# A change to a kernel

A Trainium2 kernel in raw Bass. Each change is traced through the code before it is run; then its result is given, and at the end why.

## The inputs

From the reference program:

~~~python
kernel_name = 'mk_decoder_preln_d1_seqx_r4_3bfc90'
~~~

The reference program's inputs, by name, type and shape:

~~~text
x: float32 [8, 256, 256]
ctx_1024: float32 [8, 256, 256]
L0_attn_in_proj_w: float32 [1160, 256]
L0_attn_conv_w: float32 [640, 4]
L0_attn_conv_b: float32 [640]
L0_attn_dt_bias: float32 [8]
L0_attn_A_log: float32 [8]
L0_attn_D: float32 [8]
L0_attn_ssm_norm_w: float32 [512]
L0_attn_out_proj_w: float32 [256, 512]
L0_attn_rms_w: float32 [256]
L0_attn_fc1_w: float32 [2048, 256]
L0_attn_fc2_w: float32 [256, 1024]
L0_xattn_igate_w: float32 [4, 768]
L0_xattn_igate_b: float32 [4]
L0_xattn_fgate_w: float32 [4, 768]
L0_xattn_fgate_b: float32 [4]
L0_xattn_out_w: float32 [256]
L0_ffn_w_gate: float32 [704, 256]
L0_ffn_w_up: float32 [704, 256]
L0_ffn_w_down: float32 [256, 704]
~~~

## The kernel

This version passes the check below. Parts that the changes do not touch are left out, as marked.

~~~python
from contextlib import ExitStack
import concourse.bass as bass
from concourse import mybir
F32 = mybir.dt.float32
I32 = mybir.dt.int32
BF16 = mybir.dt.bfloat16
ALU = mybir.AluOpType
ACT = mybir.ActivationFunctionType
AX = mybir.AxisListType
P = 128
B, S, D = 8, 256, 256
C = S // P
T = B * C
KD = D // P
DI = 2 * D
NH, HD, NS = 8, 64, 64
CONV = 4
NCH = (DI + 2 * NS) // P
DIN = 2 * DI + 2 * NS + NH
HM = 4 * D
KM = HM // P
XH, XD = 4, 64
FF = 704
KF = -(-FF // P)
GU_ROWS = 2 * FF // P
FFN_W = GU_ROWS * D + KD * FF
QB = 16
LN_EPS = 1e-5
GRID = 1.5 * 2.0 ** 22
SHRINK = 1.0 - 2.0 ** -22
MASKED = -1e30
LEAD = 8
COUNTS = {
# ... lines 34 to 47 left out
def row(buf, i):
    return buf[:, bass.ds(i, 1), :].rearrange("p o c -> p (o c)")
def inner(ap, n):
    return ap.unsqueeze(len(ap.shape)).to_broadcast([*ap.shape, n])
def middle(ap, n):
    return ap.unsqueeze(1).to_broadcast([ap.shape[0], n, ap.shape[1]])
def carry(eng, m):
    eng.sem_inc(m.carried, 1)
def depth_of(stages):
    return max(lag for _, lag in stages)
def step(units, stages, s):
    for stage, lag in stages:
        if 0 <= s - lag < units:
            stage(s - lag, (s - lag) % 2)
# ... lines 62 to 77 left out
def pipelines(eng, units, stages, next_units, next_stages, begin, overlap):
    depth = depth_of(stages) if stages else 0
    if stages:
        for s in range(depth):
            step(units, stages, s)
        steady(eng, units, stages, depth, min(units, begin))
        for s in range(min(units, begin), begin):
            step(units, stages, s)
    for s in range(overlap):
        step(units, stages, begin + s)
        step(next_units, next_stages, s)
    steady(eng, next_units, next_stages, overlap, next_units)
    for s in range(next_units, next_units + overlap):
        step(next_units, next_stages, s)
# ... lines 92 to 107 left out
def build(nc, a, out, stop=None):
    ctx = ExitStack()
    with ctx:
        scope = [ctx]
        def sb(name, shape, dt=F32):
            return scope[-1].enter_context(nc.sbuf_tensor(name, shape, dt))
        def plain(names):
            return {n: ctx.enter_context(nc.semaphore(n)) for n in names.split()}
# ... lines 116 to 119 left out
        ps = ctx.enter_context(nc.psum_tensor("ps", [P, 8, 512], F32))
# ... lines 121 to 164 left out
        def allot_mamba(m):
# ... lines 166 to 172 left out
            m.decay_from_start = sb("decay_from_start", [P, T, NH])
        phase(allot_mamba, (project,), (time_steps,), (scan_and_mlp,), (gates,))
        phase(mixer_and_ffn)
def constants(pool, m, filled, selected):
# ... lines 177 to 186 left out
    def diagonal(t):
        return pool.affine_select(out=t, in_=t, pattern=[[-1, P]], compare_op=ALU.not_equal, fill=1.0,
                                  base=0, channel_multiplier=1)
# ... lines 190 to 200 left out
def project(m):
# ... lines 202 to 210 left out
    PAD = CONV - 1
# ... lines 212 to 219 left out
    ORDER = [4, 0, 1, 2, 3]
    TAPS = [(m.conv_w, "conv_w"), (m.conv_b, "conv_b"), (m.head_c, "head_c")]
    m.LATER = [(m.norm_w, "norm_w"), (m.rms_w, "rms_w"), (m.w_out, "w_out"), (m.w_fc1, "w_fc1"),
               (m.gate_w, "gate_w"), (m.gate_b, "gate_b"), (m.out_w, "out_w")]
    with nc.Block() as block:
        @block.sync
        def _(sp):
            src = m.a["x"].rearrange("(t p) d -> p t d", p=P)
            def load_x(b, p):
                sp.wait_ge(x_in[p], LEAD + 8 * b - 8 * p)
                here = bass.ds(C * b, C)
                sp.dma_start(m.x_res[:, here, :], src[:, here, :]).then_inc(x_in[p], 16)
            pipeline(sp, B, [(load_x, 0)])
            for dst, name in m.LATER:
                sp.dma_start(dst[:], m.a[name]).then_inc(m.later_in, 16)
# ... lines 235 to 287 left out
        def _(pool):
            constants(pool, m, t["filled"], t["selected"])
            def rstds(b, p):
                pool.wait_ge(s["ln_mv"], LEAD + b + 1)
                carry(pool, m)
                pool.tensor_scalar(ve[:, p, :], mv[:, p, :, 1], LN_EPS, None, ALU.add).then_inc(s["ln_ve"], 1)
                pool.wait_ge(s["ln_ve"], LEAD + b + 1)
                pool.tensor_tensor(rstd[:, p, :], ve[:, p, :], m.minus_half[:, 0:C], ALU.pow).then_inc(s["ln_rstd"], 1)
            pipeline(pool, B, [(rstds, 0)])
        @block.tensor
        def _(pe):
            for count in m.to_raise:
                pe.sem_inc(count, LEAD)
            def turn_u(b, p):
                pe.wait_ge(s["u_ready"], LEAD + b + 1)
                pe.wait_ge(s["uT_ready"], LEAD + b)
                for k in range(KD):
                    for c in range(C):
                        last = pe.transpose(bank[0][:, k * S + c * P:k * S + (c + 1) * P],
                                            u_st[:, p, c, k * P:(k + 1) * P], m.ident[:])
                last.then_inc(s["u_read"], 1)
            def channels(b, p):
                pe.wait_ge(t["w_in_in"], 16 * KD)
                pe.wait_ge(s["uT_ready"], LEAD + b + 1)
                for k, ch in enumerate(ORDER):
                    n, r = NCH * b + k, (NCH * p + k) % 2
                    pe.wait_ge(s["xpad_ready"], LEAD + n - 1)
                    w0 = DI + ch * P
                    for kk in range(KD):
                        last = pe.matmul(bank[1 + r][:, 0:S], w_in[:, kk, w0:w0 + P], uT[:, p, kk, :],
                                         start=(kk == 0), stop=(kk == KD - 1))
                    last.then_inc(s["xbc_ps"], 1)
            def rows(b, p):
                pe.wait_ge(s["dt_saved"], LEAD + b)
                for c in range(C):
                    pe.wait_ge(s["z_saved"], LEAD + C * b + c - 1)
                    for kk in range(KD):
                        here, first, final = uT[:, p, kk, c * P:(c + 1) * P], kk == 0, kk == KD - 1
                        last_dt = pe.matmul(bank[7][:, c * NH:(c + 1) * NH], here, w_in[:, kk, DIN - NH:DIN],
                                            start=first, stop=final)
                        last = pe.matmul(bank[3 + c][:], here, w_in[:, kk, 0:DI], start=first, stop=final)
                    last.then_inc(s["z_ps"], 1)
                last_dt.then_inc(s["dt_ps"], 1)
            def score(b, p):
                pe.wait_ge(s["silu_ready"], LEAD + NCH * b + 1)
                pe.wait_ge(s["g_saved"], LEAD + b)
                pe.matmul(bank[6][:, 0:S], bF[:, p, 0:P], cF[:, p, :], start=True, stop=True)
                pe.matmul(bank[6][:, S:S + P], bF[:, p, P:S], cF[:, p, P:S], start=True,
                          stop=True).then_inc(s["g_ps"], 1)
            def turn_x(c):
                def stage(b, p):
                    n = C * b + c
                    pe.wait_ge(s["silu_ready"], LEAD + NCH * b + NCH)
                    pe.wait_ge(s["xs_saved"], LEAD + n)
                    for k in range(DI // P):
                        last = pe.transpose(bank[5][:, k * P:(k + 1) * P], xF[:, p, k, c * P:(c + 1) * P], m.ident[:])
                    last.then_inc(s["xsT_ps"], 1)
                return stage
            pe.wait_ge(t["selected"], 1)
            pipeline(pe, B, [(channels, 2), (score, 3), (rows, 2), (turn_x(0), 3), (turn_u, 1), (turn_x(1), 3)])
        @block.scalar
        def _(act):
# ... lines 350 to 355 left out
            def turned(b, p):
                act.wait_ge(s["u_read"], LEAD + b + 1)
                act.wait_ge(s["z_ps"], LEAD + C * (b - 1))
                act.activation(uT[:, p, :, :].rearrange("p k t -> p (k t)"), bank[0][:], ACT.Copy)\
                   .then_inc(s["uT_ready"], 1)
# ... lines 361 to 364 left out
            def pad(k):
# ... lines 366 to 370 left out
                return stage
            def silu(k):
                def stage(b, p):
                    act.wait_ge(s["conv_ready"], LEAD + NCH * b + k + 1)
                    ch = ORDER[k]
                    if k == 0:
                        act.wait_ge(s["g_ps"], LEAD + b - 1)
                        act.activation(bF[:, p, :], conv[0:NS, p, k, :], ACT.Silu, bias=m.conv_b[0:NS, ch:ch + 1])
                        act.activation(cF[:, p, :], conv[NS:P, p, k, :], ACT.Silu,
                                       bias=m.conv_b[NS:P, ch:ch + 1]).then_inc(s["silu_ready"], 1)
                    else:
                        if k == 1:
                            act.wait_ge(s["xsT_ps"], LEAD + C * (b - 1))
                        act.activation(xF[:, p, ch, :], conv[:, p, k, :], ACT.Silu,
                                       bias=m.conv_b[:, ch:ch + 1]).then_inc(s["silu_ready"], 1)
                return stage
# ... lines 387 to 392 left out
            def save_x(c):
# ... lines 394 to 397 left out
                return stage
            both = [stage for k in range(NCH) for stage in ((pad(k), 2), (silu(k), 3))]
            pipeline(act, B, [*both, (gate(0), 2), (gate(1), 2), (save_x(0), 3), (turned, 1), (save_x(1), 3),
                              (keep, 1)])
def time_steps(m):
    nc, sb, bank = m.nc, m.sb, m.bank
    W = T * NH
    flat = lambda t: t[:].rearrange("p t h -> p (t h)")
    neg_a = sb("neg_a", [P, NH])
    work = [sb(f"sp{k}", [P, W]) for k in range(4)]
    s = m.plain("ts_dve ts_act ts_pe")
    with nc.Block() as block:
        @block.vector
        def _(dve):
            steps = softplus_steps(dve, s["ts_dve"], s["ts_act"], flat(m.dt), flat(m.dt_raw), work, 1.0)
            dve.wait_ge(s["ts_act"], 2)
            dve.tensor_scalar(neg_a[:], neg_a[:], -1.0, None, ALU.mult).then_inc(s["ts_dve"], 1)
            dve.wait_ge(s["ts_dve"], steps + 1)
            dve.tensor_tensor(m.da[:], m.dt[:], middle(neg_a[:], T), ALU.mult).then_inc(s["ts_dve"], 1)
            m.da_at = steps + 2
        @block.tensor
        def _(pe):
            pe.wait_ge(s["ts_dve"], m.da_at)
            pe.matmul(bank[0][:, 0:W], m.gt[:], flat(m.da), start=True, stop=True)
            pe.matmul(bank[1][:, 0:W], m.le[:], flat(m.da), start=True, stop=True).then_inc(s["ts_pe"], 1)
        @block.scalar
        def _(act):
            act.wait_ge(s["ts_dve"], 1)
            act.activation(work[1][:], work[0][:], ACT.Exp, scale=-1.0).then_inc(s["ts_act"], 1)
            act.activation(neg_a[:], m.head_c[:, 1, :], ACT.Exp).then_inc(s["ts_act"], 1)
            act.wait_ge(s["ts_pe"], 1)
            act.activation(flat(m.decay_to_end), bank[0][:, 0:W], ACT.Exp)
            act.activation(flat(m.decay_from_start), bank[1][:, 0:W], ACT.Exp)
def softplus_steps(dve, done, exp_done, out, x, work, sign, before=0):
    absx, e, s2, acc = (w[:] for w in work)
    n = 0
    def step(ins):
        nonlocal n
        n += 1
        ins.then_inc(done, 1)
        dve.wait_ge(done, before + n)
    step(dve.scalar_tensor_tensor(absx, x, -1.0, x, ALU.mult, ALU.max))
    dve.wait_ge(exp_done, 1)
    step(dve.tensor_scalar(s2, e, 2.0, None, ALU.add))
    step(dve.reciprocal(acc, s2))
    step(dve.tensor_tensor(e, e, acc, ALU.mult))
    step(dve.tensor_tensor(s2, e, e, ALU.mult))
    TERMS = 8
    step(dve.tensor_scalar(acc, s2, 1.0 / (2 * TERMS + 1), None, ALU.mult))
    for k in range(TERMS - 1, 0, -1):
        step(dve.scalar_tensor_tensor(acc, acc, 1.0 / (2 * k + 1), s2, ALU.add, ALU.mult))
    step(dve.scalar_tensor_tensor(acc, acc, 1.0, e, ALU.add, ALU.mult))
    step(dve.tensor_scalar(absx, x, sign, 0.0, ALU.mult, ALU.max))
    step(dve.scalar_tensor_tensor(out, acc, 2.0, absx, ALU.mult, ALU.add))
    if sign < 0:
        step(dve.tensor_scalar(out, out, -1.0, None, ALU.mult))
    return n
class Quantiser:
    def __init__(self, dve, done, name, sb, width, lifted=None):
        self.dve, self.done, self.lifted = dve, done, lifted
        self.nb = width // QB
        self.lift = 0.0 if lifted is None else GRID
        self.v = sb(f"{name}_v", [P, width])
        self.g = sb(f"{name}_g", [P, width])
        self.amax = sb(f"{name}_amax", [P, self.nb])
        self.scale = sb(f"{name}_scale", [P, self.nb])
        self.inv = sb(f"{name}_inv", [P, self.nb])
    STEPS = 9
    STEPS_AWAY = 8
    def step(self, k, unit, x):
        dve, done = self.dve, self.done
        away = self.lifted is not None
        blocks = lambda t: t.rearrange("p (n q) -> p n q", q=QB)
        v, g, amax, scale, inv = self.v[:], self.g[:], self.amax[:], self.scale[:], self.inv[:]
        base = LEAD + (self.STEPS_AWAY if away else self.STEPS) * unit
        if away and k == 5:
            return
        if k > 0 and not (away and k == 6):
            dve.wait_ge(done, base + (k if k <= 5 or not away else k - 1))
        if k == 0:
            dve.tensor_reduce(amax, blocks(x), AX.X, ALU.max, apply_absolute_value=True).then_inc(done, 1)
        elif k == 1:
            dve.tensor_scalar(scale, amax, 1.0 / 6.0, 1e-12, ALU.mult, ALU.max).then_inc(done, 1)
        elif k == 2:
            dve.reciprocal(inv, scale).then_inc(done, 1)
        elif k == 3:
            dve.scalar_tensor_tensor(blocks(v), inner(inv, QB), SHRINK, blocks(x), ALU.mult, ALU.mult).then_inc(done, 1)
        elif k == 4:
            dve.tensor_scalar(g.bitcast(I32), v.bitcast(I32), 0x7F800000, None, ALU.bitwise_and).then_inc(done, 1)
        elif k == 5:
            dve.tensor_scalar(g, g, 1.0, GRID, ALU.max, ALU.mult).then_inc(done, 1)
        elif k == 6:
            if away:
                dve.wait_ge(self.lifted, LEAD + unit + 1)
            dve.scalar_tensor_tensor(v, g, self.lift, v, ALU.add, ALU.add).then_inc(done, 1)
        elif k == 7:
            dve.scalar_tensor_tensor(v, g, self.lift, v, ALU.add, ALU.subtract).then_inc(done, 1)
        else:
            dve.scalar_tensor_tensor(blocks(x), blocks(v), -1.0, inner(scale, QB), ALU.mult, ALU.mult).then_inc(done, 1)
def scan_and_mlp(m):
    nc, sb, bank = m.nc, m.sb, m.bank
    ramp = sb("ramp", [P, C, NH, P])
    E = sb("E", [P, 2, C, NH * P])
    dtx = sb("dtx", [P, 2, C, DI])
    edtx = sb("edtx", [P, 2, DI])
    g01 = sb("g01", [P, 2, P])
    dx = sb("dx", [P, C, DI])
    yg = sb("yg", [P, 2, C, DI])
    ygT = sb("ygT", [P, C, DI])
    xn = sb("xn", [P, C, D])
    junk2 = sb("junk2", [P, D], BF16)
    ms = sb("ms", [P, 2, C])
    rs = sb("rs", [P, 2, C])
    ms2 = sb("ms2", [P, 2, C])
    rs2 = sb("rs2", [P, 2, C])
    s = m.counts["scan"]
    t = m.plain("weights_scaled")
    heads = lambda ap: ap.rearrange("p (h c) -> p h c", h=NH)
    over_z = carver(m.zs[:].rearrange("p t e -> p (t e)"))
    over_x = carver(m.xs[:].rearrange("p t e -> p (t e)"))
    PAIRS = KM // 2
    w_fc2 = over_z("w_fc2", [P, KM, D])
    m.ffn_w = over_z("ffn_w", [P, FFN_W])
    gate = over_x("gate", [P, 2, 2 * S])
    hid = over_x("hid", [P, 2, KM, S])
    q = over_x("q", [P, C, D])
    qT = over_x("qT", [P, KD * S])
    kT = over_x("kT", [P, 2, KD, S])
    q_st = sb("q_st", [P, C, 6])
    q_mv = sb("q_mv", [P, C, 2])
    q_ve = sb("q_ve", [P, C])
    q_rstd = sb("q_rstd", [P, C])
    g = m.counts["mlp"]
    l = m.plain("ffn_w_in fc2_in")
    UNIT = FFN_W // B
    wq = Quantiser(nc.vector, g["wq_step"], "wq", over_z, UNIT)
    k_in = (g["k_in0"], g["k_in1"])
    BEGIN, OVERLAP = B + 2, 5
    SCANNED = LEAD + C * B
    with nc.Block() as block:
        @block.sync
        def _(sp):
            sp.wait_ge(s["yg_ready"], SCANNED)
            sp.dma_start(w_fc2, m.a["w_fc2"]).then_inc(l["fc2_in"], 16)
            sp.dma_start(m.ffn_w, m.a["ffn_w"]).then_inc(l["ffn_w_in"], 16)
            def load_k(b, p):
                sp.wait_ge(g["gates_ps"], LEAD + b - 1)
                sp.dma_start(kT[:, p, :, :], m.a["ctxT"][:, :, bass.ds(b * S, S)]).then_inc(k_in[p], 16)
            scan_stages = []
            mlp_stages = [(load_k, 0)]
            pipelines(sp, B, scan_stages, B, mlp_stages, BEGIN, OVERLAP)
        @block.gpsimd
        def _(pool):
            def ramps(b, p):
                for c in range(C):
                    n = C * b + c
                    pool.wait_ge(s["seg_ps"], LEAD + 2 * (n - 1))
                    pool.tensor_tensor(ramp[:, c, :, :], inner(row(m.da, n), P), middle(m.le[:], NH), ALU.mult)\
                        .then_inc(s["ramp_ready"], 1)
                pool.wait_ge(s["y_ps"], LEAD + C * (b - 1))
                pool.tensor_copy(g01[:, p, :], row(m.scores, b)[:, P:2 * P]).then_inc(s["g01_ready"], 1)
            def skips(b, p):
                for c in range(C):
                    n = C * b + c
                    pool.wait_ge(s["y_sum"], LEAD + n - 1)
                    pool.tensor_tensor(heads(dx[:, c, :]), heads(row(m.xs, n)), inner(m.head_c[:, 2, :], HD), ALU.mult)\
                        .then_inc(s["dx_ready"], 1)
            def norm_gate(b, p):
                pool.wait_ge(s["ms_ready"], LEAD + C * (b + 1))
                carry(pool, m)
                pool.tensor_scalar(ms[:, p, :], ms[:, p, :], 1.0 / DI, LN_EPS, ALU.mult, ALU.add).then_inc(s["ms_mean"], 1)
                pool.wait_ge(s["ms_mean"], LEAD + b + 1)
                pool.wait_ge(s["u2_ready"], LEAD + b - 1)
                pool.tensor_tensor(rs[:, p, :], ms[:, p, :], m.minus_half[:, 0:C], ALU.pow).then_inc(s["rs_ready"], 1)
            def norm_sum(b, p):
                pool.wait_ge(s["ms2_ready"], LEAD + C * (b + 1))
                carry(pool, m)
                pool.tensor_scalar(ms2[:, p, :], ms2[:, p, :], 1.0 / D, LN_EPS, ALU.mult, ALU.add)\
                    .then_inc(s["ms2_mean"], 1)
                pool.wait_ge(s["ms2_mean"], LEAD + b + 1)
                pool.tensor_tensor(rs2[:, p, :], ms2[:, p, :], m.minus_half[:, 0:C], ALU.pow).then_inc(s["rs2_ready"], 1)
            def rstds(b, p):
                pool.wait_ge(g["q_mv_ready"], LEAD + b + 1)
                carry(pool, m)
                pool.tensor_scalar(q_ve[:], q_mv[:, :, 1], LN_EPS, None, ALU.add).then_inc(g["q_ve_ready"], 1)
                pool.wait_ge(g["q_ve_ready"], LEAD + b + 1)
                pool.tensor_tensor(q_rstd[:], q_ve[:], m.minus_half[:, 0:C], ALU.pow).then_inc(g["q_rstd_ready"], 1)
            def add_mamba(b, p):
                pool.wait_ge(s["u2_ready"], LEAD + b + 1)
                carry(pool, m)
                here = bass.ds(C * b, C)
                pool.tensor_tensor(m.x_res[:, here, :], m.x_res[:, here, :], m.u_res[:, here, :], ALU.add)\
                    .then_inc(g["x_u"], 1)
            scan_stages = [(ramps, 0), (skips, 1), (norm_gate, 2), (norm_sum, 4)]
            mlp_stages = [(add_mamba, 0), (rstds, 1)]
            pipelines(pool, B, scan_stages, B, mlp_stages, BEGIN, OVERLAP)
        @block.tensor
        def _(pe):
            def decays(b, c):
                n = C * b + c
                pe.wait_ge(s["ramp_ready"], LEAD + n + 1)
                for half in range(2):
                    pe.wait_ge(s["seg_read"], LEAD + 2 * n + half - 1)
                    pe.matmul(bank[half][:], m.gt[:],
                              ramp[:, c, 4 * half:4 * half + 4, :].rearrange("p h t -> p (h t)"),
                              start=True, stop=True).then_inc(s["seg_ps"], 1)
            def turn(b, p, c):
                n = C * b + c
                pe.wait_ge(s["yg_ready"], LEAD + n + 1)
                pe.wait_ge(s["ygT_ready"], LEAD + n)
                for k in range(DI // P):
                    last = pe.transpose(bank[5][:, k * P:(k + 1) * P], yg[:, p, c, k * P:(k + 1) * P], m.ident[:])
                last.then_inc(s["ygT_ps"], 1)
            def project_out(b, c):
                n = C * b + c
                pe.wait_ge(t["weights_scaled"], 1)
                pe.wait_ge(s["ygT_ready"], LEAD + n + 1)
                if c == 0:
                    pe.wait_ge(s["u2_ready"], LEAD + b)
                for k in range(DI // P):
                    last = pe.matmul(bank[6][:, c * D:(c + 1) * D], ygT[:, c, k * P:(k + 1) * P], m.w_out[:, k, :],
                                     start=(k == 0), stop=(k == DI // P - 1))
                last.then_inc(s["o_ps"], 1)
            def mix(b, p, c):
                n = C * b + c
                pe.wait_ge(s["m_ready"], LEAD + n + 1)
                pe.wait_ge(s["dtx_ready"], LEAD + b + 1)
                pe.wait_ge(s["y_sum"], LEAD + n - 1)
                for h in range(NH):
                    last = pe.matmul(bank[2 + c][:, h * HD:(h + 1) * HD], E[:, p, c, h * P:(h + 1) * P],
                                     dtx[:, p, c, h * HD:(h + 1) * HD], start=True, stop=True)
                if c == 1:
                    pe.wait_ge(s["edtx_ready"], LEAD + b + 1)
                    pe.wait_ge(s["g01_ready"], LEAD + b + 1)
                    pe.wait_ge(s["off_ready"], LEAD + b)
                    last = pe.matmul(bank[4][:], g01[:, p, :], edtx[:, p, :], start=True, stop=True)
                last.then_inc(s["y_ps"], 1)
            def turn_xn(b, p):
                pe.wait_ge(s["xn_ready"], LEAD + b + 1)
                pe.wait_ge(s["xnT_ready"], LEAD + b)
                for k in range(KD):
                    for c in range(C):
                        last = pe.transpose(bank[7][:, k * S + c * P:k * S + (c + 1) * P],
                                            xn[:, c, k * P:(k + 1) * P], m.ident[:])
                last.then_inc(s["xnT_ps"], 1)
            def fc1(b, pair):
                n, r = PAIRS * b + pair, pair % 2
                pe.wait_ge(s["xnT_ready"], LEAD + b + 1)
                pe.wait_ge(s["seg_read"], LEAD + 2 * C * B)
                pe.wait_ge(s["y_sum"], LEAD + C * B)
                pe.wait_ge(g["hid_ready"], LEAD + n - 1)
                for half, base in ((0, 0), (2, HM)):
                    for i in range(2):
                        col = base + (2 * pair + i) * P
                        for kk in range(KD):
                            last = pe.matmul(bank[half + r][:, i * S:(i + 1) * S], m.w_fc1[:, kk, col:col + P],
                                             row(m.xnT, b)[:, kk * S:(kk + 1) * S], start=(kk == 0), stop=(kk == KD - 1))
                last.then_inc(g["fc1_ps"], 1)
            def fc2(b, p):
                pe.wait_ge(l["fc2_in"], 16)
                pe.wait_ge(s["off_ready"], LEAD + B)
                pe.wait_ge(s["ygT_ready"], LEAD + C * B)
                pe.wait_ge(g["hid_ready"], LEAD + PAIRS * (b + 1))
                pe.wait_ge(g["x1_ready"], LEAD + C * b)
                for c in range(C):
                    for k in range(KM):
                        last = pe.matmul(bank[4 + c][:, 0:D], hid[:, p, k, c * P:(c + 1) * P], w_fc2[:, k, :],
                                         start=(k == 0), stop=(k == KM - 1))
                    last.then_inc(g["fc2_ps"], 1)
            def turn_q(b, p):
                pe.wait_ge(g["q_ready"], LEAD + b + 1)
                pe.wait_ge(g["qT_kept"], LEAD + b)
                pe.wait_ge(s["u2_ready"], LEAD + B)
                for k in range(KD):
                    for c in range(C):
                        last = pe.transpose(bank[6][:, k * S + c * P:k * S + (c + 1) * P], q[:, c, k * P:(k + 1) * P],
                                            m.ident[:])
                last.then_inc(g["qT_ps"], 1)
            def gates(b, p):
                pe.wait_ge(g["qT_ready"], LEAD + b + 1)
                pe.wait_ge(k_in[p], LEAD + 8 * b + (16 - 8 * p))
                pe.wait_ge(g["gates_saved"], LEAD + b)
                pe.wait_ge(s["xnT_ready"], LEAD + B)
                for c in range(C):
                    for k in range(KD):
                        pe.matmul(bank[7][:, c * 2 * XH:(c + 1) * 2 * XH], qT[:, k * S + c * P:k * S + (c + 1) * P],
                                  m.gate_w[:, k, :], start=(k == 0), stop=False)
                    for k in range(KD):
                        last = pe.matmul(bank[7][:, c * 2 * XH:(c + 1) * 2 * XH], kT[:, p, k, c * P:(c + 1) * P],
                                         m.gate_kv[:, k, :], start=False, stop=(k == KD - 1))
                last.then_inc(g["gates_ps"], 1)
            scan_stages = [ (lambda b, p: turn(b, p, 0), 2), (lambda b, p: decays(b, 0), 0), (lambda b, p: mix(b, p, 0), 1), (lambda b, p: turn(b, p, 1), 2), (lambda b, p: project_out(b, 0), 2), (lambda b, p: decays(b, 1), 0), (lambda b, p: mix(b, p, 1), 1), (lambda b, p: project_out(b, 1), 2), (turn_xn, 5)]
            mlp_stages = [ (lambda b, p: fc1(b, 0), 0), (lambda b, p: fc1(b, 1), 0), (turn_q, 2), (lambda b, p: fc1(b, 2), 0), (lambda b, p: fc1(b, 3), 0), (fc2, 1), (gates, 2)]
            pipelines(pe, B, scan_stages, B, mlp_stages, BEGIN, OVERLAP)
        @block.scalar
        def _(act):
            def decays(b, p, c):
                n = C * b + c
                act.wait_ge(s["y_ps"], LEAD + n - 3)
                for half in range(2):
                    act.wait_ge(s["seg_ps"], LEAD + 2 * n + half + 1)
                    act.activation(E[:, p, c, 512 * half:512 * (half + 1)], bank[half][:], ACT.Exp)\
                       .then_inc(s["seg_read"], 1)
            def squares(b, p, c):
                n = C * b + c
                act.wait_ge(s["yg_ready"], LEAD + n + 1)
                act.wait_ge(s["o_ps"], LEAD + n - 1)
                if c == 0:
                    act.wait_ge(s["rs_ready"], LEAD + b - 1)
                act.activation(ygT[:, c, :], yg[:, p, c, :], ACT.Square, accum_out=ms[:, p, c:c + 1])\
                   .then_inc(s["ms_ready"], 1)
            def turned(b, c):
                n = C * b + c
                act.wait_ge(s["ygT_ps"], LEAD + n + 1)
                act.wait_ge(s["ms_ready"], LEAD + n + 1)
                act.activation(ygT[:, c, :], bank[5][:], ACT.Copy).then_inc(s["ygT_ready"], 1)
            def squares2(b, p):
                act.wait_ge(s["u2_ready"], LEAD + b + 1)
                act.wait_ge(s["rs2_ready"], LEAD + b - 1)
                for c in range(C):
                    n = C * b + c
                    act.wait_ge(s["ms2_ready"], LEAD + n)
                    carry(act, m)
                    act.activation(junk2[:], row(m.u_res, n), ACT.Square,
                                   accum_out=ms2[:, p, c:c + 1]).then_inc(s["ms2_ready"], 1)
            def normed(b, p):
                act.wait_ge(s["rs2_ready"], LEAD + b + 1)
                act.wait_ge(s["xnT_ps"], LEAD + b)
                carry(act, m)
                for c in range(C):
                    last = act.activation(xn[:, c, :], row(m.u_res, C * b + c), ACT.Copy, scale=rs2[:, p, c:c + 1])
                last.then_inc(s["xn_ready"], 1)
            def turned_xn(b, p):
                act.wait_ge(s["xnT_ps"], LEAD + b + 1)
                carry(act, m)
                act.activation(row(m.xnT, b), bank[7][:], ACT.Copy).then_inc(s["xnT_ready"], 1)
            def silu(b, pair):
                n, r = PAIRS * b + pair, pair % 2
                act.wait_ge(s["yg_ready"], SCANNED)
                act.wait_ge(g["fc1_ps"], LEAD + n + 1)
                act.wait_ge(g["hid_ready"], LEAD + n - 1)
                act.activation(gate[:, r, :], bank[2 + r][:], ACT.Silu).then_inc(g["gate_ready"], 1)
            def turned_q(b, p):
                act.wait_ge(g["qT_ps"], LEAD + b + 1)
                act.wait_ge(g["gates_ps"], LEAD + b)
                act.activation(qT[:], bank[6][:], ACT.Copy).then_inc(g["qT_ready"], 1)
                act.activation(row(m.xnT, b), bank[6][:], ACT.Copy).then_inc(g["qT_kept"], 1)
            scan_stages = [ (lambda b, p: squares(b, p, 0), 2), (lambda b, p: turned(b, 0), 2), (lambda b, p: decays(b, p, 0), 0), (lambda b, p: squares(b, p, 1), 2), (lambda b, p: turned(b, 1), 2), (lambda b, p: decays(b, p, 1), 0), (turned_xn, 6), (squares2, 4), (normed, 5)]
            mlp_stages = [ (lambda b, p: silu(b, 0), 0), (lambda b, p: silu(b, 1), 0), (turned_q, 2), (lambda b, p: silu(b, 2), 0), (lambda b, p: silu(b, 3), 0)]
            pipelines(act, B, scan_stages, B, mlp_stages, BEGIN, OVERLAP)
        @block.vector
        def _(dve):
            def inputs(b, p):
                dve.wait_ge(s["y_ps"], LEAD + C * (b - 1))
                for c in range(C):
                    last = dve.tensor_tensor(heads(dtx[:, p, c, :]), heads(row(m.xs, C * b + c)),
                                             inner(row(m.dt, C * b + c), HD), ALU.mult)
                last.then_inc(s["dtx_ready"], 1)
                dve.wait_ge(s["dtx_ready"], LEAD + b + 1)
                dve.tensor_tensor(heads(edtx[:, p, :]), heads(dtx[:, p, 0, :]),
                                  inner(row(m.decay_to_end, C * b), HD), ALU.mult).then_inc(s["edtx_ready"], 1)
            def masks(b, p, c):
                n = C * b + c
                dve.wait_ge(s["seg_read"], LEAD + 2 * (n + 1))
                g = row(m.scores, b)[:, 0:P] if c == 0 else row(m.scores, b)[:, 2 * P:3 * P]
                e = heads(E[:, p, c, :])
                dve.tensor_tensor(e, e, middle(g, NH), ALU.mult).then_inc(s["m_ready"], 1)
            def outputs(b, p, c):
                n = C * b + c
                dve.wait_ge(s["y_ps"], LEAD + n + 1)
                dve.wait_ge(s["dx_ready"], LEAD + n + 1)
                dve.wait_ge(s["ygT_ps"], LEAD + n - 3)
                dve.wait_ge(s["ms_ready"], LEAD + n - 3)
                here, other = yg[:, p, c, :], dx[:, c, :]
                if c == 1:
                    dve.tensor_tensor(heads(here), heads(bank[4][:]), inner(row(m.decay_from_start, n), HD), ALU.mult)\
                       .then_inc(s["off_ready"], 1)
                    dve.wait_ge(s["off_ready"], LEAD + b + 1)
                    dve.tensor_tensor(here, here, other, ALU.add).then_inc(s["y_sum2"], 1)
                    dve.wait_ge(s["y_sum2"], LEAD + b + 1)
                    other = here
                dve.tensor_tensor(here, bank[2 + c][:], other, ALU.add).then_inc(s["y_sum"], 1)
                dve.wait_ge(s["y_sum"], LEAD + n + 1)
                dve.tensor_tensor(yg[:, p, c, :], yg[:, p, c, :], row(m.zs, n), ALU.mult).then_inc(s["yg_ready"], 1)
            def sums(b, p):
                dve.wait_ge(s["rs_ready"], LEAD + b + 1)
                dve.wait_ge(s["o_ps"], LEAD + C * (b + 1))
                for c in range(C):
                    here = row(m.u_res, C * b + c)
                    last = dve.scalar_tensor_tensor(here, bank[6][:, c * D:(c + 1) * D], rs[:, p, c:c + 1], here,
                                                    ALU.mult, ALU.add)
                last.then_inc(s["u2_ready"], 1)
            dve.wait_ge(m.later_in, 16 * len(m.LATER))
            for k in range(DI // P):
                dve.tensor_scalar(m.w_out[:, k, :], m.w_out[:, k, :], m.norm_w[:, k:k + 1], None, ALU.mult)
            for k in range(KD):
                dve.tensor_scalar(m.w_fc1[:, k, :], m.w_fc1[:, k, :], m.rms_w[:, k:k + 1], None, ALU.mult)
            dve.tensor_tensor(m.gate_kv[:], m.gate_w[:, KD:2 * KD, :], m.gate_w[:, 2 * KD:, :], ALU.add)\
               .then_inc(t["weights_scaled"], 1)
            def hidden(b, p, pair):
                n, r = PAIRS * b + pair, pair % 2
                dve.wait_ge(g["gate_ready"], LEAD + n + 1)
                if pair == 0:
                    dve.wait_ge(g["fc2_ps"], LEAD + C * (b - 1))
                dve.tensor_tensor(hid[:, p, 2 * pair:2 * pair + 2, :].rearrange("p k t -> p (k t)"), bank[r][:],
                                  gate[:, r, :], ALU.mult).then_inc(g["hid_ready"], 1)
            def residual(b, p):
                dve.wait_ge(g["x_u"], LEAD + b + 1)
                for c in range(C):
                    n = C * b + c
                    dve.wait_ge(g["fc2_ps"], LEAD + n + 1)
                    dve.tensor_tensor(row(m.x_res, n), row(m.x_res, n), bank[4 + c][:, 0:D], ALU.add)\
                       .then_inc(g["x1_ready"], 1)
                dve.wait_ge(g["x1_ready"], LEAD + C * (b + 1))
                carry(dve, m)
                for c in range(C):
                    last = dve.bn_stats(q_st[:, c, :], row(m.x_res, C * b + c))
                last.then_inc(g["q_stats"], 1)
                dve.wait_ge(g["q_stats"], LEAD + b + 1)
                carry(dve, m)
                for c in range(C):
                    last = dve.bn_aggr(q_mv[:, c, :], q_st[:, c, :])
                last.then_inc(g["q_mv_ready"], 1)
            def gate_rows(b, p):
                dve.wait_ge(g["gates_ps"], LEAD + b + 1)
                dve.tensor_tensor(m.graw[:, bass.ds(C * b, C), :],
                                  bank[7][:, 0:C * 2 * XH].rearrange("p (c g) -> p c g", c=C),
                                  middle(m.gate_b[:], C), ALU.add).then_inc(g["gates_saved"], 1)
            def norm(b, p):
                dve.wait_ge(g["q_rstd_ready"], LEAD + b + 1)
                dve.wait_ge(g["qT_ps"], LEAD + b)
                for c in range(C):
                    last = dve.tensor_scalar(q[:, c, :], row(m.x_res, C * b + c), q_mv[:, c, 0:1], q_rstd[:, c:c + 1],
                                             ALU.subtract, ALU.mult)
                last.then_inc(g["q_ready"], 1)
            def weights(first, end):
                def stage(b, p):
                    if first == 0:
                        dve.wait_ge(l["ffn_w_in"], 16)
                        dve.wait_ge(g["wq_step"], LEAD + Quantiser.STEPS * b)
                    for k in range(first, end):
                        wq.step(k, b, m.ffn_w[:, bass.ds(b * UNIT, UNIT)])
                return stage
            def pair(k):
                return lambda b, p: hidden(b, p, k)
            scan_stages = [ (sums, 3), (inputs, 0), (lambda b, p: outputs(b, p, 0), 1), (lambda b, p: masks(b, p, 0), 0), (lambda b, p: outputs(b, p, 1), 1), (lambda b, p: masks(b, p, 1), 0)]
            mlp_stages = [ (pair(0), 0), (weights(0, 3), 1), (pair(1), 0), (weights(3, 5), 1), (pair(2), 0), (weights(5, 7), 1), (pair(3), 0), (weights(7, 9), 1), (residual, 1), (gate_rows, 2), (norm, 1)]
            pipelines(dve, B, scan_stages, B, mlp_stages, BEGIN, OVERLAP)
def gates(m):
    nc, sb, bank = m.nc, m.sb, m.bank
    ROWS = B * XH
    m.rows_dram = nc.dram_tensor("running_max", (ROWS, 3, S), BF16).ap()
    parts = sb("max_parts", [ROWS, 3, S], BF16)
    rest = sb("max_rest", [ROWS, 2, S])
    ig = sb("ig", [P, C, ROWS])
    fg = sb("fg", [P, C, ROWS])
    lf = sb("lf", [P, C * ROWS])
    work = [sb(f"lsp{k}", [P, C * ROWS]) for k in range(4)]
    igT, lfT, cs, aT, R, nm = (sb(n, [ROWS, S]) for n in ("igT", "lfT", "cs", "aT", "R", "nm"))
    ones = sb("ones", [ROWS, S])
    s = m.plain("gt_dve gt_act gt_pe gt_ones gt_row w_turned w_saved")
    groups = []
    for kk in range(KD):
        for j in range(0, GU_ROWS, 4):
            js = range(j, min(j + 4, GU_ROWS))
            groups.append(([m.ffn_w[:, jj * D + kk * P:jj * D + (kk + 1) * P] for jj in js],
                           m.w_gu[:, kk, j * P:(j + len(js)) * P]))
    for kk in range(KF):
        w = min(P, FF - kk * P)
        at = GU_ROWS * D + kk * P
        groups.append(([m.ffn_w[:, at + i * FF:at + i * FF + w] for i in range(KD)], m.w_dn[0:w, kk, :]))
    BETWEEN = 6
    by_chunk = lambda lo: m.graw[:, :, lo:lo + XH].rearrange("p (b c) h -> p c b h", c=C)
    split = lambda t: t[:].rearrange("p c (b h) -> p c b h", h=XH)
    with nc.Block() as block:
        @block.gpsimd
        def _(pool):
            pool.memset(ones[:], 1.0).then_inc(s["gt_ones"], 1)
        @block.vector
        def _(dve):
            for c in range(C):
                dve.tensor_copy(split(fg)[:, c], by_chunk(XH)[:, c])
                last = dve.tensor_copy(split(ig)[:, c], by_chunk(0)[:, c])
            last.then_inc(s["gt_dve"], 1)
            dve.wait_ge(s["gt_dve"], 1)
            n = 1 + softplus_steps(dve, s["gt_dve"], s["gt_act"], lf[:], fg[:].rearrange("p c r -> p (c r)"), work, -1.0, 1)
            m.lf_at = n
            def step(ins):
                nonlocal n
                n += 1
                ins.then_inc(s["gt_dve"], 1)
                dve.wait_ge(s["gt_dve"], n)
            dve.wait_ge(s["gt_pe"], 1)
            dve.tensor_copy(igT[:], bank[0][0:ROWS, 0:S])
            step(dve.tensor_copy(lfT[:], bank[1][0:ROWS, 0:S]))
            dve.wait_ge(s["gt_ones"], 1)
            step(dve.tensor_tensor_scan(cs[:], ones[:], lfT[:], 0.0, ALU.mult, ALU.add))
            step(dve.scalar_tensor_tensor(aT[:], cs[:], -1.0, lfT[:], ALU.mult, ALU.add))
            step(dve.tensor_tensor(aT[:], aT[:], igT[:], ALU.add))
            step(dve.tensor_tensor_scan(R[:], aT[:], aT[:], -3e38, ALU.max, ALU.max))
            step(dve.tensor_tensor(nm[:], cs[:], R[:], ALU.add))
            m.nm_at = n
            step(dve.tensor_copy(parts[:, 0, :], R[:]))
            step(dve.tensor_tensor(rest[:, 0, :], R[:], parts[:, 0, :], ALU.subtract))
            step(dve.tensor_copy(parts[:, 1, :], rest[:, 0, :]))
            step(dve.tensor_tensor(rest[:, 1, :], rest[:, 0, :], parts[:, 1, :], ALU.subtract))
            step(dve.tensor_copy(parts[:, 2, :], rest[:, 1, :]))
            m.parts_at = n
            dve.tensor_scalar(m.out_w[:], m.out_w[:], 1.0, None, ALU.add)
            dve.wait_ge(s["gt_pe"], 2)
            dve.tensor_copy(m.a_tok[:], bank[2][:, 0:C * ROWS])
            dve.tensor_scalar(m.nm_tok[:], bank[3][:, 0:C * ROWS], 1e-8, None, ALU.add)
        @block.scalar
        def _(act):
            act.wait_ge(s["gt_dve"], 2)
            act.activation(work[1][:], work[0][:], ACT.Exp, scale=-1.0).then_inc(s["gt_act"], 1)
            def save(n):
                dst = groups[n][1]
                act.wait_ge(s["w_turned"], n + 1)
                act.activation(dst, bank[4 + n % 4][0:dst.shape[0], 0:dst.shape[1]], ACT.Copy).then_inc(s["w_saved"], 1)
            for n in range(BETWEEN):
                save(n)
            act.wait_ge(s["gt_dve"], m.nm_at)
            act.activation(nm[:], nm[:], ACT.Exp, scale=-1.0).then_inc(s["gt_act"], 1)
            for n in range(BETWEEN, len(groups)):
                save(n)
        @block.sync
        def _(sp):
            sp.wait_ge(s["gt_dve"], m.parts_at)
            sp.dma_start(m.rows_dram, parts[:]).then_inc(s["gt_row"], 16)
            sp.wait_ge(s["gt_row"], 16)
        @block.tensor
        def _(pe):
            pe.wait_ge(s["gt_dve"], m.lf_at)
            for c in range(C):
                pe.transpose(bank[0][0:ROWS, c * P:(c + 1) * P], ig[:, c, :], m.ident[:])
                last = pe.transpose(bank[1][0:ROWS, c * P:(c + 1) * P], lf[:, c * ROWS:(c + 1) * ROWS], m.ident[:])
            last.then_inc(s["gt_pe"], 1)
            def turn(n):
                if n >= 4:
                    pe.wait_ge(s["w_saved"], n - 3)
                for k, src in enumerate(groups[n][0]):
                    last = pe.transpose(bank[4 + n % 4][0:src.shape[1], k * P:(k + 1) * P], src, m.ident[:])
                last.then_inc(s["w_turned"], 1)
            for n in range(BETWEEN):
                turn(n)
            pe.wait_ge(s["gt_act"], 2)
            for c in range(C):
                pe.transpose(bank[2][:, c * ROWS:(c + 1) * ROWS], aT[:, c * P:(c + 1) * P], m.ident[0:ROWS, 0:ROWS])
                last = pe.transpose(bank[3][:, c * ROWS:(c + 1) * ROWS], nm[:, c * P:(c + 1) * P],
                                    m.ident[0:ROWS, 0:ROWS])
            last.then_inc(s["gt_pe"], 1)
            for n in range(BETWEEN, len(groups)):
                turn(n)
def mixer_and_ffn(m):
    nc, sb, bank, ps = m.nc, m.sb, m.bank, m.ps
    rmax = sb("rmax", [P, 2, XH * S], BF16)
    v = sb("v", [P, 2, C, XH * (XD + 1)])
    kT = sb("kT2", [P, 2, KD, S])
    qT = sb("qT2", [P, 2, KD, S])
    w0 = sb("w0", [P, 2, XH, S])
    w1 = sb("w1", [P, 2, XH, P])
    den = sb("den", [P, 2, C * XH])
    h = sb("h", [P, 2, C * XH, XD])
    sq = sb("sq", [P, C * XH, XD])
    mu = sb("h_mean", [P, C * XH])
    var = sb("var", [P, 2, C * XH])
    rv = sb("rv", [P, 2, C * XH])
    s = m.counts["mlstm"]
    arrived = (s["in0"], s["in1"])
    r_in = (s["r_in0"], s["r_in1"])
    BEGIN, OVERLAP = B - 2, 5
    v_in = (s["v_in0"], s["v_in1"])
    t = m.plain("ones_set")
    def both(ap):
        return ap.rearrange("p (c h) -> p c h", c=C)
    HALF = FF // 2
# ... lines 975 to 988 left out
    with nc.Block() as block:
        @block.sync
        def _(sp):
            def load_r(b, p):
                sp.wait_ge(s["arg1_ps"], LEAD + b - 1)
                carry(sp, m)
                sp.dma_start(rmax[0:3, p, :].rearrange("j (h t) -> j h t", h=XH),
                             m.rows_dram[bass.ds(b * XH, XH), :, :].rearrange("h j t -> j h t")).then_inc(r_in[p], 16)
            def load_qk(b, p):
                sp.wait_ge(s["qk_ps"], LEAD + C * (b - 1))
                carry(sp, m)
                sp.dma_start(kT[:, p, :, :], m.a["ctxT"][:, :, bass.ds(b * S, S)]).then_inc(arrived[p], 16)
                sp.dma_start(qT[:, p, :, :].rearrange("p k t -> p (k t)"), row(m.xnT, b)).then_inc(arrived[p], 16)
            def load_v(b, p):
                sp.wait_ge(s["num_ps"], LEAD + b - 1)
                carry(sp, m)
                for c in range(C):
                    sp.dma_start(v[:, p, c, :].rearrange("p (h e) -> p h e", h=XH)[:, :, 0:XD],
                                 m.a["ctx"][bass.ds((C * b + c) * P, P), :].rearrange("p (h e) -> p h e", h=XH))\
                      .then_inc(v_in[p], 16)
            sp.wait_ge(t["ones_set"], 1)
            def store(t, p):
                sp.wait_ge(f["y_ready"], LEAD + t + 1)
                sp.dma_start(m.out[bass.ds(t, 1), :, :].rearrange("o p d -> (o p) d"), y[:, p, :])\
                  .then_inc(y_out[p], 16)
            mixer = [(load_r, 0), (load_qk, 0), (load_v, 0)]
            forward = [(store, 5)]
            pipelines(sp, B, mixer, T, forward, BEGIN, OVERLAP)
            for each in y_out:
                sp.wait_ge(each, LEAD + 16 * (T // 2))
        @block.tensor
        def _(pe):
# ... lines 1021 to 1102 left out
            forward = [(turn_h, 4), (gate_up, 2), (down, 4), (turn_x, 1)]
            pipelines(pe, B, mixer, T, forward, BEGIN, OVERLAP)
        @block.scalar
        def _(act):
            def exps(b, p):
                for c, (w, src_ps, done) in enumerate(((w0, s["arg0_ps"], s["w0_exp"]), (w1, s["arg1_ps"], s["w1_exp"]))):
                    act.wait_ge(s["num_ps"], LEAD + b - 1)
                    act.wait_ge(src_ps, LEAD + b + 1)
                    carry(act, m)
                    width = S - c * P
                    for i in range(XH):
                        par, k = i // 2, i % 2
                        src = bank[par][:, k * S:(k + 1) * S] if c == 0 else bank[2][:, i * P:(i + 1) * P]
                        at = c * B * XH + 2 * k + par
                        last = act.activation(w[:, p, i, :], src, ACT.Exp,
                                              bias=m.a_tok[:, bass.ds(b * XH + at, 1)])
                    last.then_inc(done, 1)
            def squares(b, p):
                act.wait_ge(s["c_ready"], LEAD + b + 1)
                act.wait_ge(s["v_ready"], LEAD + b)
                act.activation(sq[:].rearrange("p g e -> p (g e)"), h[:, p, :, :].rearrange("p g e -> p (g e)"),
                               ACT.Square).then_inc(s["sq_ready"], 1)
            def turned_h(t, p):
                act.wait_ge(f["hT_ps"], LEAD + t + 1)
                act.wait_ge(f["dn_ps"], LEAD + t - 1)
                flat = hT[:, p, :, :].rearrange("p k t -> p (k t)")
                w = FF - (KF - 1) * P
                act.activation(flat[:, 0:4 * P], bank[5][:], ACT.Copy)
                act.activation(flat[:, 4 * P:5 * P], bank[6][:, 0:P], ACT.Copy)
                act.activation(flat[0:w, 5 * P:6 * P], bank[6][0:w, P:2 * P], ACT.Copy).then_inc(f["hT_ready"], 1)
            def silu(t, p):
                act.wait_ge(f["gu_ps"], LEAD + t + 1)
                act.wait_ge(f["h_prod"], LEAD + t)
                act.activation(sg[:].rearrange("p (j n) -> p j n", j=2), ps[:, 1:3, 0:HALF], ACT.Silu)\
                   .then_inc(f["sg_ready"], 1)
            def turned_x(t, p):
                act.wait_ge(f["xT_ps"], LEAD + t + 1)
                act.wait_ge(f["gu_ps"], LEAD + t - 1)
                act.activation(xT[:, p, :], bank[0][:, 0:KD * P], ACT.Copy).then_inc(f["xT_ready"], 1)
            def lift_h(t, p):
                act.wait_ge(f["hq_step"], LEAD + Quantiser.STEPS_AWAY * t + 5)
                act.activation(hq.g[:], hq.g[:], ACT.Relu, bias=m.grid_bias[:], scale=GRID).then_inc(f["h_lifted"], 1)
            def lift_x(t, p):
                act.wait_ge(f["xq_step"], LEAD + Quantiser.STEPS_AWAY * t + 5)
                act.activation(xq.g[:], xq.g[:], ACT.Relu, bias=m.grid_bias[:], scale=GRID).then_inc(f["x_lifted"], 1)
            mixer = [(exps, 0), (squares, 1)]
            forward = [(turned_h, 4), (lift_h, 3), (lift_x, 1), (silu, 2), (turned_x, 1)]
            pipelines(act, B, mixer, T, forward, BEGIN, OVERLAP)
        @block.vector
        def _(dve):
            def weights(b, p, c):
                n = C * b + c
                w, done = ((w0, s["w0_exp"]), (w1, s["w1_exp"]))[c]
                dve.wait_ge(s["qk_ps"], LEAD + n + 1)
                dve.wait_ge(done, LEAD + b + 1)
                for k in range(2 if c == 0 else 1):
                    mine = (w[:, p, 2 * k:2 * k + 2, :] if c == 0 else w[:, p, :, :]).rearrange("p k t -> p (k t)")
                    last = dve.scalar_tensor_tensor(mine, bank[3 + k if c == 0 else 5][:], XD ** -0.5, mine, ALU.mult,
                                                    ALU.mult)
                last.then_inc(s["w_ready"], 1)
            def normalise(b, p):
# ... lines 1164 to 1167 left out
                STEPS = 5
# ... lines 1169 to 1195 left out
            def tile_stats(t, p):
# ... lines 1197 to 1201 left out
                dve.bn_aggr(mv[:, p, :], st[:, p, :]).then_inc(f["f_mv_ready"], 1)
            def norm(t, p):
                dve.wait_ge(f["f_rstd_ready"], LEAD + t + 1)
                dve.wait_ge(f["xT_ps"], LEAD + t - 1)
# ... lines 1206 to 1231 left out
            last = [stage for k in range(6, 9) for stage in ((step_h(k), 3), (step_x(k), 1))]
            mixer = [(lambda b, p: weights(b, p, 0), 0), (variance, 2), (normalise, 1), (lambda b, p: weights(b, p, 1), 0), (scale, 2)]
            forward = [(product, 3), (norm, 1), *first, (output, 5), (tile_stats, 0), *last]
            pipelines(dve, B, mixer, T, forward, BEGIN, OVERLAP)
        @block.gpsimd
        def _(pool):
            def rstds(b, p):
                pool.wait_ge(s["v_ready"], LEAD + b + 1)
                pool.wait_ge(s["hn_ready"], LEAD + b - 1)
                carry(pool, m)
                pool.tensor_scalar(var[:, p, :], var[:, p, :], 1.0 / XD, LN_EPS, ALU.mult, ALU.add).then_inc(s["v_mean"], 1)
                pool.wait_ge(s["v_mean"], LEAD + b + 1)
                pool.tensor_tensor(rv[:, p, :], var[:, p, :], m.minus_half[:, 0:C * XH], ALU.pow).then_inc(s["v_rstd"], 1)
            def residual(b, p):
                pool.wait_ge(s["hn_ready"], LEAD + b + 1)
                rows = h[:, p, :, :].rearrange("p (c h) e -> p c (h e)", c=C)
                pool.tensor_tensor(rows, rows, middle(m.out_w[:], C), ALU.mult).then_inc(s["hn_scaled"], 1)
                pool.wait_ge(s["hn_scaled"], LEAD + b + 1)
                here = m.x_res[:, bass.ds(C * b, C), :]
                pool.tensor_tensor(here, here, rows, ALU.add).then_inc(s["x2_ready"], C)
            pool.memset(rmax[:], 0.0)
            pool.memset(v[:], 1.0).then_inc(t["ones_set"], 1)
            def tile_rstd(t, p):
                pool.wait_ge(f["f_mv_ready"], LEAD + t + 1)
                carry(pool, m)
                pool.tensor_scalar(ve[:, p, :], mv[:, p, 1:2], LN_EPS, None, ALU.add).then_inc(f["f_ve_ready"], 1)
                pool.wait_ge(f["f_ve_ready"], LEAD + t + 1)
                pool.tensor_tensor(rstd[:, p, :], ve[:, p, :], m.minus_half[:, 0:1], ALU.pow).then_inc(f["f_rstd_ready"], 1)
            mixer = [(rstds, 2), (residual, 2)]
            forward = [(tile_rstd, 0)]
            pipelines(pool, B, mixer, T, forward, BEGIN, OVERLAP)
def kernel(**inputs):
    import numpy as np
# ... lines 1265 to 1273 left out
    def tiles(v):
        return v.reshape(-1, P, *v.shape[1:]).swapaxes(0, 1)
    def spread(v):
        return np.broadcast_to(v, (P, *v.shape))
# ... lines 1278 to 1299 left out
    aps = {k[3:]: nc.dram_tensor(k, v.shape, mybir.dt.from_np(v.dtype), kind="ExternalInput").ap()
           for k, v in arrays.items()}
    out = nc.dram_tensor("out", (T, P, D), F32, kind="ExternalOutput").ap()
# ... lines 1303 to 1305 left out
STOP = None
~~~

## The check

Each version is built for the chip and then run in the instruction-level simulator with its race detector on. The run must end, and the outputs must be finite and agree with the reference within bounds. A version can fail by a data race, a semaphore race, a deadlock, NaN or inf, wrong values, a read of memory that it has not written, or a refusal by the build. The simulator fills memory that was never written with NaN and refuses most reads of bytes that still belong to an earlier tile.

## Change 1, to the kernel above

~~~diff
--- before.py
+++ after.py
@@ -532,7 +532,7 @@
     UNIT = FFN_W // B
     wq = Quantiser(nc.vector, g["wq_step"], "wq", over_z, UNIT)
     k_in = (g["k_in0"], g["k_in1"])
-    BEGIN, OVERLAP = B + 2, 5
+    BEGIN, OVERLAP = B + 2, 4
     SCANNED = LEAD + C * B
     with nc.Block() as block:
         @block.sync
@@ -687,7 +687,9 @@
                                          m.gate_kv[:, k, :], start=False, stop=(k == KD - 1))
                 last.then_inc(g["gates_ps"], 1)
             scan_stages = [ (lambda b, p: turn(b, p, 0), 2), (lambda b, p: decays(b, 0), 0), (lambda b, p: mix(b, p, 0), 1), (lambda b, p: turn(b, p, 1), 2), (lambda b, p: project_out(b, 0), 2), (lambda b, p: decays(b, 1), 0), (lambda b, p: mix(b, p, 1), 1), (lambda b, p: project_out(b, 1), 2), (turn_xn, 5)]
-            mlp_stages = [ (lambda b, p: fc1(b, 0), 0), (lambda b, p: fc1(b, 1), 0), (turn_q, 2), (lambda b, p: fc1(b, 2), 0), (lambda b, p: fc1(b, 3), 0), (fc2, 1), (gates, 2)]
+            mlp_stages = [
+                (lambda b, p: fc1(b, 0), 0), (lambda b, p: fc1(b, 1), 0), (lambda b, p: fc1(b, 2), 0),
+                (lambda b, p: fc1(b, 3), 0), (fc2, 1), (turn_q, 2), (gates, 3)]
             pipelines(pe, B, scan_stages, B, mlp_stages, BEGIN, OVERLAP)
         @block.scalar
         def _(act):
@@ -743,7 +745,7 @@
                 act.activation(qT[:], bank[6][:], ACT.Copy).then_inc(g["qT_ready"], 1)
                 act.activation(row(m.xnT, b), bank[6][:], ACT.Copy).then_inc(g["qT_kept"], 1)
             scan_stages = [ (lambda b, p: squares(b, p, 0), 2), (lambda b, p: turned(b, 0), 2), (lambda b, p: decays(b, p, 0), 0), (lambda b, p: squares(b, p, 1), 2), (lambda b, p: turned(b, 1), 2), (lambda b, p: decays(b, p, 1), 0), (turned_xn, 6), (squares2, 4), (normed, 5)]
-            mlp_stages = [ (lambda b, p: silu(b, 0), 0), (lambda b, p: silu(b, 1), 0), (turned_q, 2), (lambda b, p: silu(b, 2), 0), (lambda b, p: silu(b, 3), 0)]
+            mlp_stages = [ (lambda b, p: silu(b, 0), 0), (lambda b, p: silu(b, 1), 0), (lambda b, p: silu(b, 2), 0), (lambda b, p: silu(b, 3), 0), (turned_q, 2)]
             pipelines(act, B, scan_stages, B, mlp_stages, BEGIN, OVERLAP)
         @block.vector
         def _(dve):
@@ -841,7 +843,7 @@
             def pair(k):
                 return lambda b, p: hidden(b, p, k)
             scan_stages = [ (sums, 3), (inputs, 0), (lambda b, p: outputs(b, p, 0), 1), (lambda b, p: masks(b, p, 0), 0), (lambda b, p: outputs(b, p, 1), 1), (lambda b, p: masks(b, p, 1), 0)]
-            mlp_stages = [ (pair(0), 0), (weights(0, 3), 1), (pair(1), 0), (weights(3, 5), 1), (pair(2), 0), (weights(5, 7), 1), (pair(3), 0), (weights(7, 9), 1), (residual, 1), (gate_rows, 2), (norm, 1)]
+            mlp_stages = [ (pair(0), 0), (weights(0, 3), 1), (pair(1), 0), (weights(3, 5), 1), (pair(2), 0), (weights(5, 7), 1), (pair(3), 0), (weights(7, 9), 1), (residual, 1), (gate_rows, 3), (norm, 1)]
             pipelines(dve, B, scan_stages, B, mlp_stages, BEGIN, OVERLAP)
 def gates(m):
     nc, sb, bank = m.nc, m.sb, m.bank
~~~

### Trace

1. Hunks in order.
- `OVERLAP` goes from 5 to 4 in `scan_and_mlp`, on all five engines. `BEGIN` stays 10.
- PE `mlp_stages`: `turn_q` (lag 2, bank 6, `q`, `qT_ps`) moves after `fc2`. `gates` (bank 7, `qT`, `kT`, `gates_ps`) goes from lag 2 to 3.
- ACT: `turned_q` (bank 6, `qT`, `m.xnT`) moves after the four `silu` stages, still at lag 2.
- DVE: `gate_rows` (bank 7, `m.graw`, `gates_saved`) goes from lag 2 to 3.

2. Does a shorter overlap drop scan work? Scan steps run 0..9, then 10..13. The longest lag is ACT `(turned_xn, 6)`, whose unit 7 falls at 7+6=13, the last step. PE `turn_xn` ends at 12, `normed` at 12, `squares2` and Pool `norm_sum` at 11, and DVE `sums` at 10. All units run.

3. Does the mlp side keep all its units? Steps 0..3 run in the overlap, 4..7 in `steady`, and 8..11 in the tail. `gates(7)` and `gate_rows(7)` fall at 10, and `turn_q(7)` at 9. At step 4, the smallest unit is 4-3=1, so every stage is active in the steady part. The body of `steady` is left out. Its start moves from 5 to 4 and its steps from 3 to 4; the printed lines give nothing against that.

4. Can the new order block at the start? PE mlp step 3 (scan step 13) runs `fc1(3,*)`, `fc2(2)`, `turn_q(1)`, `gates(0)`. `gates(0)` waits `xnT_ready >= LEAD+8`. That comes from ACT `turned_xn(7)` at step 13, ahead of `silu(3,*)`, and it needs PE `turn_xn(7)` from step 12. `turn_xn(7)` needs `normed(7)` at ACT step 12, which precedes that step's mlp stages. No cycle.

5. Middle trip, s=5. PE: `fc1(5,0..3)`, `fc2(4)`, `turn_q(3)`, `gates(2)`.
- `fc1(5,3)`, n=23, needs `hid_ready >= LEAD+22`, so pairs 0 and 1 of unit 5. DVE does them before `residual(4)`.
- `fc2(4)` needs `hid_ready >= LEAD+20` and `x1_ready >= LEAD+8`, both from DVE step 4.
- `turn_q(3)` needs `q_ready >= LEAD+4`, from `norm(3)` at DVE step 4, and `qT_kept >= LEAD+3`, from `turned_q(2)` at ACT step 4.
- `gates(2)` needs `qT_ready >= LEAD+3` (ACT step 4) and `gates_saved >= LEAD+2` (`gate_rows(1)`, DVE step 4).
Each wait reaches back a step, or to work that precedes the dependent on its queue.

6. ACT at s=5: `silu(5,*)`, then `turned_q(3)`, waiting for `qT_ps >= LEAD+4` and `gates_ps >= LEAD+3`. The second is `gates(2)`, now on PE after `turn_q(3)`. Does `gates(2)` wait for this `turned_q`? Only for `turned_q(2)`. DVE `gate_rows(2)` then passes, and `norm(4)` waits `qT_ps >= LEAD+4`, that same `turn_q(3)`. Closed without a cycle.

7. Single buffer `qT`: could `turned_q(3)` overwrite it before `gates(2)` reads? `act.wait_ge(g["gates_ps"], LEAD + b)` with b=3 demands exactly three finished gates. Bank 6: `turn_q(b)` waits `qT_kept >= LEAD+b`, set by the later of the two ACT reads. The first use is guarded by `u2_ready >= LEAD+B`.

8. Two `kT` slots with a later reader: `load_k(2)` refills slot 0 after `gates_ps >= LEAD+1`, which is `gates(0)`. SP stalls one step longer, but has nothing else queued, and `gates(1)` uses `load_k(1)`, already issued after `gates_ps >= LEAD+0`. Thresholds: `gates(0)` wants LEAD+16 on `k_in0`, `gates(1)` LEAD+16 on `k_in1`, `gates(2)` LEAD+32. A slot has one DMA in flight, so the Trainium skill's DMA page warning about two sharing a semaphore is met.

9. Bank 7: `gates(b+1)` waits `gates_saved >= LEAD+b+1` before writing over what `gate_rows(b)` reads. `turned_xn(7)` is closed by `xnT_ready >= LEAD+B`. Within the bank, c=0's group is finished before c=1's `start=True`; the PSUM page says this clears bits, not data.

10. Could `turned_q(b)` overwrite `m.xnT` row b while `fc1(b)` reads it? ACT already waited `fc1_ps` for all pairs of b in `silu`. `q` is rewritten by `norm(b)` only after `qT_ps >= LEAD+b`. `q_mv` and `q_rstd` order is unchanged: `norm(b)` precedes `residual(b+1)` on DVE.

11. Tail: `gate_rows(7)` at step 10 needs `gates(7)` at PE step 10, which needs `turned_q(7)` from ACT step 9. `load_k(7)` needs `gates(5)` at PE step 8. Everything drains before the block ends.

12. Weighing: no fault was found. The riskiest new access is `gates(b)` reading `qT` one step later, closed by the `gates_ps` wait in `turned_q`. The remaining doubt is the unprinted `steady`. The forecast is a pass.

Verdict before the run: it passes the check (chance of passing: 94 in 100).

### Result

The version passed the check.

## Why change 1 passed

A near version deadlocked:

~~~text
DeadlockException: Deadlock detected!
simulate(): machine quiescent with 46 timeline(s) still parked — deadlock:
  core 0 I-1780: parked on SemWait { wait: SyncWait { sync_type: semaphore, id: 170, ant_name: Some("gates_ps"), wait_mode: sem_ge_imm, wait_value: Some(9), wait_reg: None }, receive_overhead_ns: 0 }
  core 0 I-2088: parked on SemWait { wait: SyncWait { sync_type: semaphore, id: 163, ant_name: Some("q_mv_ready"), wait_mode: sem_ge_imm, wait_value: Some(11), wait_reg: None }, receive_overhead_ns: 8 }
[cut]
~~~

From that version to this one:

~~~diff
--- before.py
+++ after.py
@@ -533,5 +533,5 @@
     wq = Quantiser(nc.vector, g["wq_step"], "wq", over_z, UNIT)
     k_in = (g["k_in0"], g["k_in1"])
-    BEGIN, OVERLAP = B + 1, 5
+    BEGIN, OVERLAP = B + 2, 4
     SCANNED = LEAD + C * B
     with nc.Block() as block:
@@ -689,6 +689,6 @@
             scan_stages = [ (lambda b, p: turn(b, p, 0), 2), (lambda b, p: decays(b, 0), 0), (lambda b, p: mix(b, p, 0), 1), (lambda b, p: turn(b, p, 1), 2), (lambda b, p: project_out(b, 0), 2), (lambda b, p: decays(b, 1), 0), (lambda b, p: mix(b, p, 1), 1), (lambda b, p: project_out(b, 1), 2), (turn_xn, 5)]
             mlp_stages = [
-                (lambda b, p: fc1(b, 0), 0), (gates, 3), (lambda b, p: fc1(b, 1), 0), (lambda b, p: fc1(b, 2), 0),
-                (lambda b, p: fc1(b, 3), 0), (fc2, 1), (turn_q, 2)]
+                (lambda b, p: fc1(b, 0), 0), (lambda b, p: fc1(b, 1), 0), (lambda b, p: fc1(b, 2), 0),
+                (lambda b, p: fc1(b, 3), 0), (fc2, 1), (turn_q, 2), (gates, 3)]
             pipelines(pe, B, scan_stages, B, mlp_stages, BEGIN, OVERLAP)
         @block.scalar
@@ -746,5 +746,5 @@
                 act.activation(row(m.xnT, b), bank[6][:], ACT.Copy).then_inc(g["qT_kept"], 1)
             scan_stages = [ (lambda b, p: squares(b, p, 0), 2), (lambda b, p: turned(b, 0), 2), (lambda b, p: decays(b, p, 0), 0), (lambda b, p: squares(b, p, 1), 2), (lambda b, p: turned(b, 1), 2), (lambda b, p: decays(b, p, 1), 0), (turned_xn, 6), (squares2, 4), (normed, 5)]
-            mlp_stages = [ (lambda b, p: silu(b, 0), 0), (lambda b, p: silu(b, 1), 0), (turned_q, 2), (lambda b, p: silu(b, 2), 0), (lambda b, p: silu(b, 3), 0)]
+            mlp_stages = [ (lambda b, p: silu(b, 0), 0), (lambda b, p: silu(b, 1), 0), (lambda b, p: silu(b, 2), 0), (lambda b, p: silu(b, 3), 0), (turned_q, 2)]
             pipelines(act, B, scan_stages, B, mlp_stages, BEGIN, OVERLAP)
         @block.vector
~~~

The tightest place is the last scan unit. PE `gates(0)` waits `pe.wait_ge(s["xnT_ready"], LEAD + B)`, value 16, which only ACT `turned_xn(7)` supplies, at scan step 7+6=13. Each engine's program order, plus `step(units, stages, begin + s)` before `step(next_units, next_stages, s)`, decides the case; this rule comes from the code. With `BEGIN = B + 2`, scan step 13 is paired with mlp step 3, where `gates` of lag 3 first runs, so ACT has done `turned_xn(7)` before `silu(3,*)` and `turned_q(1)`.

The near version had `B + 1`: `gates(0)` stood beside scan step 12, and `turned_xn(7)` came one step later. PE held `gates(0)` before `fc1(3,1)`; ACT needed `fc1(3,1)` for `silu(3,1)` before it could reach step 13. That closes a cycle. The printed waits follow: `gates_ps` 9 is likely SP `load_k(2)`, and `q_mv_ready` 11 is Pool `rstds(2)`, starved because `fc2(2)` sits behind `gates(0)`. PE's and ACT's own waits are in the cut part.

With the new stage order but `B + 1`, `turned_q(1)` waiting for `gates(0)` would still close a cycle (not run). So `BEGIN` decides. The kernel before the change also had `B + 2`, and its `gates` stood last in its PE step, after all four `fc1`.

On a chip. No chip run of this version is shown, and a pass in the simulator leaves that open.

The trace in hindsight. The forecast was right. Step 4 decided it: it pairs mlp step 3 with scan step 13 and places `turned_xn(7)` ahead of `silu(3,*)`, exactly the order the near version lacked. Step 7 correctly closes `qT` reuse, and steps 5 and 6 the steady waits. Step 3 rested on the left-out `steady`; the pass settles that doubt for this run. Step 12 named `qT` as the riskiest access, while the near run points to the order step 4 had already closed.

To carry over. When the overlap of two software pipelines or a stage's lag changes, pair the first trip of each new-phase stage that waits for the old phase's final count with the step that produces that count, and check that no engine must pass a dependent wait before reaching it.
